# A change to a kernel

A Trainium2 kernel in Tile. Each change is traced through the code before it is run; then its result is given, and at the end why.

## The inputs

From the reference program:

~~~python
kernel_name = 'mk_adj_resnorm_d2_adj_64_6da680'
def setup_inputs(seed: int = 0):
    np.random.seed(seed)
    _w = jnp.asarray
    def _rec_inputs():
        import jax
        import jax.numpy as jnp
        _gk = jax.random.key(seed)
        x = -9.806e-05 + 1 * jax.random.normal(jax.random.fold_in(_gk, 1), (4096, 64), jnp.float32)
        _a = jax.random.bernoulli(jax.random.fold_in(_gk, 2), 0.00390625, (4096, 4096))
        _af = _a.astype(jnp.float32)
        adj = _af
        return x, adj
    x, adj = _rec_inputs()
    def _L0_gnn_setup():
        import jax, jax.numpy as jnp
        import numpy as np
        N, D_IN, D_OUT = (8192, 64, 64)
        MAX_NEIGH = 100
        DECAY = 0.5
        key = jax.random.key(seed)
        k1, k2, k3, k4 = jax.random.split(key, 4)
        stdv = 1.0 / np.sqrt(D_OUT)
        inputs = {'input': jax.random.normal(k1, (N, D_IN), dtype=jnp.float32), 'adj': jax.random.randint(k2, (N, N), 0, 2).astype(jnp.float32), 'weight': jax.random.uniform(k3, (D_IN, D_OUT), minval=-stdv, maxval=stdv, dtype=jnp.float32), 'bias': jax.random.uniform(k4, (D_OUT,), minval=-stdv, maxval=stdv, dtype=jnp.float32)}
        return inputs
    _L0_gnn_all = _L0_gnn_setup()
    _L0_gnn_in = {k: v for k, v in _L0_gnn_all.items() if k in ('weight', 'bias', )}
    del _L0_gnn_all
    def _L1_gnn_setup():
        import jax, jax.numpy as jnp
        import numpy as np
        N, D_IN, D_OUT = (16384, 64, 64)
        AVG_DEG = 32.0
        L2_EPS = 1e-12
        key = jax.random.key(seed)
        kx, ka, kw, kb = jax.random.split(key, 4)
        X = jax.random.normal(kx, (N, D_IN), dtype=jnp.float32)
        adj = (jax.random.uniform(ka, (N, N)) < AVG_DEG / N).astype(jnp.float32)
        bound = 1.0 / np.sqrt(2 * D_IN)
        W = jax.random.uniform(kw, (2 * D_IN, D_OUT), dtype=jnp.float32, minval=-bound, maxval=bound)
        b = jax.random.uniform(kb, (D_OUT,), dtype=jnp.float32, minval=-bound, maxval=bound)
        return {'X': X, 'adj': adj, 'W': W, 'b': b}
    _L1_gnn_all = _L1_gnn_setup()
    _L1_gnn_in = {k: v for k, v in _L1_gnn_all.items() if k in ('W', 'b', )}
    del _L1_gnn_all
    return {
        "x": x,
        "adj": adj,
        "L0_gnn_weight": _L0_gnn_in["weight"],
        "L0_gnn_bias": _L0_gnn_in["bias"],
        "L1_gnn_W": _L1_gnn_in["W"],
        "L1_gnn_b": _L1_gnn_in["b"],
    }
~~~

## The kernel

This version passes the check below.

~~~python
from collections import defaultdict
from contextlib import ExitStack
import concourse.bass as bass
import concourse.tile as tile
from concourse import mybir
from concourse.bass import ts
from concourse._compat import with_exitstack
F32 = mybir.dt.float32
BF16 = mybir.dt.bfloat16
FP16 = mybir.dt.float16
F8 = mybir.dt.float8e4
I16 = mybir.dt.int16
I32 = mybir.dt.int32
AF = mybir.ActivationFunctionType
ALU = mybir.AluOpType
AX = mybir.AxisListType
PE = mybir.EngineType.PE
ACT = mybir.EngineType.Activation
DVE = mybir.EngineType.DVE
POOL = mybir.EngineType.Pool
SP = mybir.EngineType.SP
P = 128
R = 512
TB = R // P
KB = 4
H = P // 2
MAX_NEIGH = 100
STEP = 128.0
W_EXP = 127 - MAX_NEIGH
LO = 2048.0
LN_EPS = 1e-5
L2_EPS = 1e-12
QUOTA = 4
KEPT = 4
@with_exitstack
def adj_resnorm_kernel(
    ctx: ExitStack,
    tc: tile.TileContext,
    x: bass.AP,
    x_pairs: bass.AP,
    adjT: bass.AP,
    w0: bass.AP,
    b0: bass.AP,
    w1: bass.AP,
    b1: bass.AP,
    out: bass.AP,
):
    nc = tc.nc
    D = w0.shape[0]
    NG, NK = adjT.shape[0], adjT.shape[1]
    NB = NK * KB
    NH = 2 * NB
    NS = NG * NK
    PSUM = bass.MemoryType.PSUM
    const = ctx.enter_context(tc.tile_pool(name="const", bufs=1))
    a16p = ctx.enter_context(tc.tile_pool(name="a16", bufs=23))
    a8p = ctx.enter_context(tc.tile_pool(name="a8", bufs=KEPT * (NK - KEPT)))
    wp = ctx.enter_context(tc.tile_pool(name="wp", bufs=2))
    epi = ctx.enter_context(tc.tile_pool(name="epi", bufs=2))
    one = ctx.enter_context(tc.tile_pool(name="one", bufs=3))
    small = ctx.enter_context(tc.tile_pool(name="small", bufs=2))
    ps_v = ctx.enter_context(tc.tile_pool(name="ps_v", bufs=2, space=PSUM))
    ps_a = ctx.enter_context(tc.tile_pool(name="ps_a", bufs=1, space=PSUM))
    ps_m = ctx.enter_context(tc.tile_pool(name="ps_m", bufs=2, space=PSUM))
    ctx.enter_context(tc.manual_schedule(engines={PE, ACT, DVE, POOL, SP}))
    chunks = []
    for g in range(NG):
        n = 1 if g == 0 else 2 if g < 4 else 4
        chunks += [[(g, k) for k in range(k0, k0 - n, -1)] for k0 in range(NK - 1, -1, -n)]
    steps = [s for c in chunks for s in c]
    when = {s: i for i, s in enumerate(steps)}
    A = [[None] * NK for _ in range(NG)]
    loads = iter(steps)
    def load_next(n=1, pieces=1):
        for _ in range(n):
            s = next(loads, None)
            if s is None:
                return
            g, k = s
            a = a16p.tile([P, KB, R], BF16, tag="a16", name=f"a16_{g}_{k}")
            for h in range(pieces):
                qs = slice(h * KB // pieces, (h + 1) * KB // pieces)
                nc.gpsimd.dma_start(out=a[:, qs, :], in_=adjT[g, k][:, qs, :])
            A[g][k] = a
    x1 = const.tile([P, NB, D], F32, name="x1")
    xhl = const.tile([P, NB, 2 * D], FP16, name="xhl")
    x1hl = const.tile([P, NB, 2 * D], FP16, name="x1hl")
    c1 = const.tile([P, NB, D], F32, name="c1")
    xp = c1
    def load_xp(k):
        nc.gpsimd.dma_start(out=xp[:, ts(k, KB), :], in_=x_pairs[:, ts(k, KB), :])
    def load_x(g):
        nc.gpsimd.dma_start(out=x1[:, ts(g, TB), :], in_=x[:, ts(g, TB), :])
    load_next(1, pieces=2)
    dist = epi.tile([P, P], I32, tag="hT", name="dist")
    nc.gpsimd.iota(dist, [[1, P]], base=0, channel_multiplier=-1)
    load_next()
    of_p = epi.tile([P, P], I32, tag="y", name="of_p")
    nc.gpsimd.iota(of_p, [[2, KB], [2 * KB, 16], [1, 2]], base=0, channel_multiplier=-1)
    of_m = epi.tile([P, P], I32, tag="z", name="of_m")
    nc.gpsimd.iota(of_m, [[4, 2], [1, 2], [2 * KB, 16], [2, 2]], base=0, channel_multiplier=-1)
    load_xp(NK - 1)
    for k in range(NK - 2, 2, -1):
        load_next()
        load_xp(k)
    idle = epi.tile([P, R], BF16, tag="near", name="idle")
    nc.vector.memset(idle, 0.0)
    PW = 2 * NK - 2
    pick = const.tile([P, PW + 32], BF16, name="pick")
    nc.vector.memset(pick, 0.0)
    nc.vector.memset(pick[0:H, PW : PW + 1], 1.0)
    nc.vector.memset(pick[H:P, PW + 1 : PW + 2], 1.0)
    ones = const.tile([P, 1], BF16, name="ones")
    nc.vector.memset(ones, 1.0)
    zero = const.tile([P, 1], F32, name="zero")
    nc.vector.memset(zero, 0.0)
    eps_ln = const.tile([P, 1], F32, name="eps_ln")
    nc.vector.memset(eps_ln, LN_EPS)
    ident = const.tile([P, P], F32, name="ident")
    nc.vector.tensor_scalar(ident, dist, 0.0, None, ALU.is_equal)
    has = epi.tile([P, P], BF16, tag="sq", name="has")
    nc.vector.tensor_scalar(has, of_p, 0.0, None, ALU.is_equal)
    past = epi.tile([P, P], BF16, tag="hT", name="past")
    nc.vector.tensor_scalar(past, of_m, 0.0, None, ALU.is_lt)
    mine = const.tile([P, 2 * NK, H], BF16, name="mine")
    for q in range(KB):
        rows = slice(q * 32, (q + 1) * 32)
        one_hot = ident[rows, q * 32 : q * 32 + 2 * NK].unsqueeze(2).to_broadcast([32, 2 * NK, H])
        if q % 2:
            nc.scalar.mul(mine[rows], one_hot, STEP)
        else:
            nc.vector.tensor_scalar(mine[rows], one_hot, STEP, None, ALU.mult)
    tri = const.tile([P, H], BF16, name="tri")
    for c in range(2):
        rows = slice(c * H, (c + 1) * H)
        nc.vector.tensor_scalar(tri[rows], dist[rows, rows], 0.0, -STEP, ALU.is_lt, ALU.mult)
        nc.vector.scalar_tensor_tensor(
            tri[rows], ident[rows, rows], STEP * MAX_NEIGH, tri[rows], ALU.mult, ALU.add
        )
    most = const.tile([P, 1], F32, name="most")
    nc.vector.memset(most, MAX_NEIGH)
    less = const.tile([P, 1], F32, name="less")
    nc.vector.memset(less, -STEP * MAX_NEIGH)
    w0_sb = const.tile([P, D], F32, name="w0_sb")
    wn_sb = const.tile([P, D], F32, name="wn_sb")
    w1_sb = const.tile([D + 1, 2 * D], F32, name="w1_sb")
    b0_sb = const.tile([P, D], F32, name="b0_sb")
    part = {}
    deg = const.tile([P, NB], F32, name="deg")
    least = const.tile([P, NB], F32, name="least")
    power = const.tile([P, 2 * TB], F32, name="power")
    nc.vector.memset(power, -0.5)
    x1T = const.tile([D + 1, R], F32, name="x1T")
    nc.vector.memset(x1T[D : D + 1, :], 1.0)
    def load_weights():
        nc.sync.dma_start(out=w0_sb[0:D, :], in_=w0)
        nc.sync.dma_start(out=w0_sb[D:P, :], in_=w0)
        nc.sync.dma_start(out=b0_sb, in_=b0.partition_broadcast(P))
        nc.sync.dma_start(out=w1_sb[0:D, 0:D], in_=w1[0:D, :])
        nc.sync.dma_start(out=w1_sb[0:D, D : 2 * D], in_=w1[D : 2 * D, :])
        nc.sync.dma_start(out=w1_sb[D : D + 1, 0:D], in_=b1[None, :])
        nc.sync.dma_start(out=wn_sb[0:D, :], in_=w1[D : 2 * D, :])
        nc.sync.dma_start(out=wn_sb[D:P, :], in_=w1[D : 2 * D, :])
    xrs = {}
    def split_x(k):
        bs = ts(k, KB)
        nc.scalar.copy(xhl[:, bs, 0:D], xp[:, bs, :])
        xrs[k] = epi.tile([P, KB, D], F32, tag="z", name=f"xr_{k}")
        nc.gpsimd.tensor_tensor(xrs[k], xp[:, bs, :], xhl[:, bs, 0:D], ALU.subtract)
    def split_x_low(k):
        nc.vector.tensor_scalar(xhl[:, ts(k, KB), D : 2 * D], xrs[k], LO, None, ALU.mult)
    def prepare():
        nc.vector.tensor_scalar(w0_sb[0:D, :], w0_sb[0:D, :], 2.0**W_EXP, None, ALU.mult)
        nc.vector.tensor_scalar(w0_sb[D:P, :], w0_sb[D:P, :], 2.0**W_EXP / LO, None, ALU.mult)
        nc.vector.memset(w1_sb[D : D + 1, D : 2 * D], 0.0)
    def prepare_last():
        nc.vector.tensor_scalar(wn_sb[D:P, :], wn_sb[D:P, :], 1.0 / LO, None, ALU.mult)
    def add_b0(g):
        xs = x1[:, ts(g, TB), :]
        nc.gpsimd.tensor_tensor(xs, xs, b0_sb.unsqueeze(1).to_broadcast([P, TB, D]), ALU.add)
    cnt = {}
    cs = {}
    near = {}
    def count(g, k, first, last):
        if first:
            cnt[g] = ps_m.tile([P, R], F32, tag="m", name=f"cnt_{g}_{k}")
        for q in range(KB):
            nc.tensor.matmul(
                cnt[g][q * 32 : (q + 1) * 32, :],
                lhsT=pick[:, PW - 2 * k : PW - 2 * k + 32],
                rhs=A[g][k][:, q, :],
                start=first,
                stop=last,
            )
        if last:
            new = one.tile([P, R], BF16, tag="cs", name=f"cs_{g}_{k}")
            if g in cs:
                nc.vector.tensor_tensor(new, cnt[g], cs[g], ALU.add)
            else:
                nc.vector.tensor_copy(new, cnt[g])
            cs[g] = new
    def spread(g, k):
        pr = ps_m.tile([P, R], F32, tag="m", name=f"rep_{g}_{k}")
        nc.tensor.matmul(pr, lhsT=further, rhs=cs[g], start=True, stop=True)
        near[g] = epi.tile([P, R], BF16, tag="near", name=f"near_{g}_{k}")
        nc.scalar.activation(near[g], pr, AF.Relu, bias=most, scale=-1.0)
    halves = [slice(0, H), slice(H, P)]
    def weigh(g, k, nr):
        w = wp.tile([P, KB, R], I16, tag="w", name=f"w_{g}_{k}")
        v = [ps_v.tile([P, 2, R], F32, tag="v", name=f"v_{g}_{k}_{i}") for i in range(2)]
        for i in range(2):
            for r in range(2):
                for c in range(2):
                    nc.tensor.matmul(
                        v[i][halves[c], r, :],
                        lhsT=tri[halves[r], :],
                        rhs=A[g][k][halves[r], 2 * i + c, :],
                        start=True,
                        stop=False,
                    )
        for i in range(2):
            for r in range(2):
                rows = slice((2 * i + r) * 32, (2 * i + r + 1) * 32)
                nc.tensor.matmul(
                    v[i][:, r, :],
                    lhsT=mine[rows, 2 * k : 2 * k + 2, :],
                    rhs=nr[rows, :],
                    start=False,
                    stop=True,
                )
        nc.scalar.activation(w[:, 0:2, :], v[0], AF.Relu, bias=less)
        nc.vector.tensor_scalar(w[:, 2:4, :], v[1], -STEP * MAX_NEIGH, 0.0, ALU.add, ALU.max)
        return w
    acc0 = {}
    def gather(g, k, w):
        if k == NK - 1:
            acc0[g] = ps_a.tile([P, R], F32, tag="acc0", name=f"acc0_{g}")
        for q in range(KB):
            b = k * KB + q
            nc.tensor.matmul(
                acc0[g],
                lhsT=xhl[:, b, :],
                rhs=w[:, q, :].bitcast(BF16),
                start=(k, q) == (NK - 1, 0),
                stop=(k, q) == (0, KB - 1),
            )
    def second(acc, g, b, first, last):
        nc.tensor.matmul(acc, lhsT=x1hl[:, b, :], rhs=A[g][b // KB][:, b % KB, :], start=first, stop=last)
    to_keep = [(g, k, h) for g in range(KEPT) for k in range(NK - 1, KEPT - 1, -1) for h in range(2)]
    kept = {}
    def keep_next():
        if not to_keep:
            return
        g, k, h = to_keep.pop(0)
        if h == 0:
            kept[g, k] = a8p.tile([P, KB, R], F8, tag="a8", name=f"a8_{g}_{k}")
        qs = slice(h * KB // 2, (h + 1) * KB // 2)
        nc.scalar.copy(kept[g, k][:, qs, :], A[g][k][:, qs, :], saturate=False)
        if h == 1:
            A[g][k] = kept[g, k]
    jobs = [(0, 0, 2), (1, 0, 2), (2, 0, 2), (3, 0, 3), (2, 2, 4), (0, 2, 4), (1, 2, 4)]
    jobs += [(4, 0, 4), (5, 0, 5), (6, 0, 3)]
    have = {g: 0 for g in range(NG)}
    acc1 = {}
    todo = [(g, b, b == k0 * KB, b == k1 * KB - 1) for g, k0, k1 in jobs for b in range(k0 * KB, k1 * KB)]
    def ready(i, g, b):
        k = b // KB
        return i >= NK * (k + 1) + 6 and i >= when[g, k]
    def evict_part(g):
        acc = acc1.pop(g)
        if g in part:
            nc.vector.tensor_tensor(part[g], acc, part[g], ALU.add)
        else:
            part[g] = const.tile([P, R], F32, name=f"part_{g}")
            nc.vector.tensor_copy(part[g], acc)
    def some_sums(i, n):
        done = None
        while n and todo and done is None and ready(i, todo[0][0], todo[0][1]):
            g, b, first, last = todo.pop(0)
            if first:
                acc1[g] = ps_a.tile([P, R], F32, tag="acc1", name=f"acc_part_{g}_{b}")
            second(acc1[g], g, b, first, last)
            have[g] = b // KB + 1
            n -= 1
            if last:
                done = g
        return done
    ep = {}
    def root_a(v, eps, name):
        s = small.tile([P, v.shape[1]], F32, tag="s", name=f"s_{name}")
        nc.scalar.activation(s, v, AF.Sqrt, bias=eps)
        return s
    def root_b(s, v, eps, name):
        q = small.tile([P, v.shape[1]], F32, tag="q", name=f"q_{name}")
        nc.vector.tensor_tensor(q, s, s, ALU.mult)
        nc.vector.scalar_tensor_tensor(q, q, eps, v, ALU.add, ALU.add)
        r = small.tile([P, v.shape[1]], F32, tag="r", name=f"r_{name}")
        nc.vector.reciprocal(q, q)
        nc.vector.scalar_tensor_tensor(r, s, 2.0, q, ALU.mult, ALU.mult)
        return r
    def root_p(v, eps, name, tag):
        n = v.shape[1]
        r = small.tile([P, n], F32, tag=tag, name=f"{tag}_{name}")
        if eps:
            nc.gpsimd.tensor_scalar(r, v, eps, None, ALU.add)
            v = r
        nc.gpsimd.tensor_tensor(r, v, power[:, 0:n], ALU.pow)
        return r
    def moments(y, name):
        n = y.shape[1]
        st = small.tile([P, n, 6], F32, tag="st", name=f"st_{name}")
        mv = small.tile([P, n, 2], F32, tag="mv", name=f"mv_{name}")
        for t in range(n):
            nc.vector.bn_stats(st[:, t, :], y[:, t, :])
        for t in range(n):
            nc.vector.bn_aggr(mv[:, t, :], st[:, t, :])
        return mv
    def first_hT(g):
        ep["hT", g] = epi.tile([P, R], F32, tag="hT", name=f"hT0_{g}")
        nc.scalar.copy(ep["hT", g], acc0[g])
    def first_pz(g):
        pz = ep["pz", g] = ps_m.tile([P, TB, D + 1], F32, tag="m", name=f"pz0_{g}")
        for t in range(TB):
            nc.tensor.matmul(pz[:, t, 0:D], lhsT=ep["hT", g][:, ts(t, P)], rhs=w0_sb, start=True, stop=True)
        for t in range(TB):
            nc.tensor.matmul(pz[:, t, D : D + 1], lhsT=cs[g][:, ts(t, P)], rhs=ones, start=True, stop=True)
    def first_y(g):
        pz = ep["pz", g]
        y = ep["y", g] = epi.tile([P, TB, D], F32, tag="y", name=f"y0_{g}")
        nc.vector.tensor_tensor(y, pz[:, :, 0:D], x1[:, ts(g, TB), :], ALU.add)
        nc.vector.tensor_scalar(deg[:, ts(g, TB)], pz[:, :, D], 1.0, 1.0, ALU.add, ALU.max)
    def first_mv(g):
        ep["mv", g] = moments(ep["y", g], f"l0_{g}")
    def first_least(g):
        m = least[:, ts(g, TB)]
        nc.vector.tensor_scalar(m, deg[:, ts(g, TB)], L2_EPS, None, ALU.mult)
        nc.vector.tensor_tensor(m, m, m, ALU.mult)
    def first_s(g):
        ep["s", g] = root_a(ep["mv", g][:, :, 1], eps_ln, f"l0_{g}")
    def first_r(g):
        ep["r", g] = root_b(ep["s", g], ep["mv", g][:, :, 1], eps_ln, f"l0_{g}")
    def first_x1(g):
        mv, y, r = ep["mv", g], ep["y", g], ep["r", g]
        for t in range(TB):
            nc.vector.tensor_scalar(
                x1[:, g * TB + t, :], y[:, t, :], mv[:, t, 0:1], r[:, t : t + 1], ALU.subtract, ALU.mult
            )
    def first_hi(g):
        nc.scalar.copy(x1hl[:, ts(g, TB), 0:D], x1[:, ts(g, TB), :])
    def first_xl(g):
        xl = ep["xl", g] = epi.tile([P, TB, D], F32, tag="z", name=f"xl_{g}")
        nc.vector.tensor_tensor(xl, x1[:, ts(g, TB), :], x1hl[:, ts(g, TB), 0:D], ALU.subtract)
    def first_lo(g):
        nc.scalar.mul(x1hl[:, ts(g, TB), D : 2 * D], ep["xl", g], LO)
    def first_px(g):
        px = ep["px", g] = ps_m.tile([D, R], F32, tag="m", name=f"px_{g}")
        for t in range(TB):
            nc.tensor.transpose(px[:, ts(t, P)], x1[:, g * TB + t, :], ident)
    def first_x1T(g):
        nc.scalar.copy(x1T[0:D, :], ep["px", g])
    def first_pu(g):
        pu = ep["pu", g] = ps_m.tile([P, TB, 2 * D], F32, tag="m", name=f"pu_{g}")
        for t in range(TB):
            nc.tensor.matmul(pu[:, t, :], lhsT=x1T[:, ts(t, P)], rhs=w1_sb, start=True, stop=True)
    def first_c1(g):
        pu = ep["pu", g]
        t1 = epi.tile([P, TB, D], F32, tag="sq", name=f"t1_{g}")
        nc.vector.tensor_tensor(t1, pu[:, :, 0:D], deg[:, ts(g, TB)].unsqueeze(2).to_broadcast([P, TB, D]), ALU.mult)
        nc.vector.tensor_tensor(c1[:, ts(g, TB), :], pu[:, :, D : 2 * D], t1, ALU.add)
    hooks = defaultdict(list)
    def at(i, engine, fn, *args):
        hooks[i, engine].append((fn, args))
    def run(i, engine):
        for fn, args in hooks.pop((i, engine), []):
            fn(*args)
    for k in range(NK):
        i = when[0, k]
        at(i, POOL, split_x, k)
        at(i, DVE, split_x_low, k)
    at(NK - 2, DVE, prepare)
    at(2 * NK + 2, DVE, prepare_last)
    for g in range(NG):
        at(NK * g + 3, POOL, load_x, g)
        at(NK * g + 7, POOL, add_b0, g)
    for g in range(NG - 1):
        i = NK * (g + 1)
        at(i + 1, ACT, first_hT, g)
        at(i + 1, PE, first_pz, g)
        at(i + 2, DVE, first_y, g)
        at(i + 2, DVE, first_mv, g)
        at(i + 3, "ACT, late", first_s, g)
        at(i + 4, DVE, first_r, g)
        at(i + 4, DVE, first_x1, g)
        at(i + 5, ACT, first_hi, g)
        at(i + 5, DVE, first_xl, g)
        at(i + 5, PE, first_px, g)
        at(i + 6, ACT, first_lo, g)
        at(i + 6, ACT, first_x1T, g)
        at(i + 6, PE, first_pu, g)
        at(i + 6, DVE, first_least, g)
        at(i + 8, DVE, first_c1, g)
    pi = ps_m.tile([P, R], F32, tag="m", name="pi")
    for i in range(12):
        nc.tensor.matmul(pi, lhsT=idle[:, 0:P], rhs=idle, start=True, stop=True)
    pf = ps_m.tile([P, P], F32, tag="m", name="pf")
    nc.tensor.matmul(pf, lhsT=has[0:NH, :], rhs=past[0:NH, :], start=True, stop=True)
    further = const.tile([P, P], BF16, name="further")
    nc.vector.tensor_copy(further, pf)
    count(0, NK - 1, True, True)
    nc.vector.memset(w0_sb, 0.0)
    load_weights()
    spread(0, NK - 1)
    held = None
    for c, chunk in enumerate(chunks):
        ahead = chunks[c + 1] if c + 1 < len(chunks) else []
        n, m = len(chunk), len(ahead)
        shares = [ahead[i * m // n : (i + 1) * m // n] for i in range(n)]
        for i in range(0, n - 1, 2):
            shares[i : i + 2] = [shares[i] + shares[i + 1], []]
        nr = near[chunk[0][0]]
        for (g, k), share in zip(chunk, shares):
            i = when[g, k]
            run(i, ACT)
            run(i, POOL)
            load_next()
            if i < 3:
                load_xp(2 - i)
            w = weigh(g, k, nr) if i == 0 else None
            for s in share:
                count(*s, s == ahead[0], s == ahead[-1])
            w = w or weigh(g, k, nr)
            run(i, "ACT, late")
            done = some_sums(i, QUOTA)
            if share and share[-1] == ahead[-1]:
                spread(*ahead[-1])
            if i >= NK:
                keep_next()
            if held is not None:
                gather(*held)
            held = (g, k, w)
            run(i, PE)
            run(i, DVE)
            if done is not None:
                evict_part(done)
    assert not todo
    L = NG - 1
    acc = {}
    a_half, b_half = slice(0, R // 2), slice(R // 2, R)
    def own(g, b0, b1):
        for b in range(b0, b1):
            second(acc[g], g, b, b == have[g] * KB, b == NB - 1)
    def own_half(rows, b0, b1):
        for b in range(b0, b1):
            nc.tensor.matmul(
                acc[L, rows.start],
                lhsT=x1hl[:, b, :],
                rhs=A[L][b // KB][:, b % KB, rows],
                start=b == 0,
                stop=b == NB - 1,
            )
    def last_hT(g):
        ep["hT", g] = epi.tile([P, R], F32, tag="hT", name=f"hT1_{g}")
        if g in part:
            nc.vector.tensor_tensor(ep["hT", g], acc[g], part[g], ALU.add)
        else:
            nc.scalar.copy(ep["hT", g], acc[g])
    def half_hT(rows):
        if rows.start == 0:
            ep["hT", L] = epi.tile([P, R], F32, tag="hT", name=f"hT1_{L}")
        nc.scalar.copy(ep["hT", L][:, rows], acc[L, rows.start])
    def unit(*slabs):
        return "_".join(map(str, slabs)), [g * TB + t for g in slabs for t in range(TB)]
    def half_unit(h):
        return f"{L}{'ab'[h]}", [L * TB + 2 * h, L * TB + 2 * h + 1]
    def spans(bs):
        for t in range(0, len(bs), TB):
            n = min(TB, len(bs) - t)
            yield slice(t, t + n), slice(bs[t], bs[t] + n)
    def last_pz(u):
        name, bs = u
        pz = ep["pz1", name] = ps_m.tile([P, len(bs), D], F32, tag="m", name=f"pz1_{name}")
        for t, b in enumerate(bs):
            h = ep["hT", b // TB]
            nc.tensor.matmul(pz[:, t, :], lhsT=h[:, ts(b % TB, P)], rhs=wn_sb, start=True, stop=True)
    def last_z(u):
        name, bs = u
        z = ep["z", name] = epi.tile([P, len(bs), D], F32, tag="z", name=f"z_{name}")
        for t, c in spans(bs):
            nc.vector.tensor_tensor(z[:, t, :], ep["pz1", name][:, t, :], c1[:, c, :], ALU.add)
    def last_sq(u, on_act):
        name, bs = u
        z = ep["z", name]
        sq = ep["sq", name] = epi.tile([P, len(bs), D], F32, tag="sq", name=f"sq_{name}")
        if on_act:
            nc.scalar.activation(sq, z, AF.Relu)
            nc.scalar.activation(sq, sq, AF.Square)
        else:
            nc.vector.scalar_tensor_tensor(sq, z, 0.0, z, ALU.max, ALU.mult)
    def last_ss(u):
        name, bs = u
        ss = ep["ss", name] = small.tile([P, len(bs)], F32, tag="ss", name=f"ss_{name}")
        nc.vector.tensor_reduce(ss, ep["sq", name], AX.X, ALU.add)
        for t, c in spans(bs):
            nc.vector.tensor_tensor(ss[:, t], ss[:, t], least[:, c], ALU.max)
    def last_rn(u, on_pool):
        name, bs = u
        ss = ep["ss", name]
        if on_pool:
            ep["rn", name] = root_p(ss, None, name, "rn")
        else:
            ep["rn", name] = root_b(root_a(ss, zero, f"n_{name}"), ss, zero, f"n_{name}")
    def last_y(u, on_pool):
        name, bs = u
        n = len(bs)
        y = ep["y1", name] = epi.tile([P, n, D], F32, tag="y", name=f"y1_{name}")
        rn = ep["rn", name].unsqueeze(2).to_broadcast([P, n, D])
        nc.vector.scalar_tensor_tensor(y, ep["z", name], 0.0, rn, ALU.max, ALU.mult)
        engine = nc.gpsimd if on_pool else nc.vector
        for t, c in spans(bs):
            engine.tensor_tensor(y[:, t, :], y[:, t, :], x1[:, c, :], ALU.add)
    def last_mv(u):
        name, bs = u
        ep["mv1", name] = moments(ep["y1", name], f"l1_{name}")
    def last_r(u, on_pool):
        name, bs = u
        mv = ep["mv1", name]
        if not on_pool:
            s1 = root_a(mv[:, :, 1], eps_ln, f"l1_{name}")
            ep["r1", name] = root_b(s1, mv[:, :, 1], eps_ln, f"l1_{name}")
            return
        r = ep["r1", name] = root_p(mv[:, :, 1], LN_EPS, name, "r1")
        off = ep["off", name] = small.tile([P, len(bs)], F32, tag="off", name=f"off_{name}")
        nc.gpsimd.tensor_tensor(off, mv[:, :, 0], r, ALU.mult)
        nc.gpsimd.tensor_scalar(off, off, -1.0, None, ALU.mult)
    def last_o(u, on_act):
        name, bs = u
        y, mv, r = ep["y1", name], ep["mv1", name], ep["r1", name]
        o = wp.tile([P, len(bs), D], F32, tag="w", name=f"o_{name}")
        for t in range(len(bs)):
            if on_act:
                off = ep["off", name]
                nc.scalar.activation(
                    o[:, t, :], y[:, t, :], AF.Identity, bias=off[:, t : t + 1], scale=r[:, t : t + 1]
                )
            else:
                nc.vector.tensor_scalar(
                    o[:, t, :], y[:, t, :], mv[:, t, 0:1], r[:, t : t + 1], ALU.subtract, ALU.mult
                )
        for t, c in spans(bs):
            g, c0 = divmod(c.start, TB)
            nc.sync.dma_start(out=out[g][:, c0 : c0 + c.stop - c.start, :], in_=o[:, t, :])
    gather(*held)
    run(NS, DVE)
    first_hT(L)
    va = ps_v.tile([P, 2, R], F32, tag="v", name="va")
    vb = ps_v.tile([P, 2, R], F32, tag="v", name="vb")
    def acc_of(g, tag, rows=R, name=None):
        return ps_a.tile([P, rows], F32, tag=tag, name=f"acc_right_{name or g}")
    acc.update({5: va[:, 0, :], 2: vb[:, 0, :], 1: va[:, 1, :], 4: vb[:, 1, :]})
    acc[0] = acc_of(0, "acc1")
    last = L * KB
    own(5, 20, 24)
    first_pz(L)
    first_y(L)
    first_mv(L)
    first_s(L)
    first_r(L)
    first_x1(L)
    first_hi(L)
    first_xl(L)
    first_lo(L)
    first_least(L)
    own(5, 24, last)
    own(2, 16, last)
    first_px(L)
    first_x1T(L)
    own(0, 16, 24)
    own(5, last, NB)
    last_hT(5)
    own(2, last, NB)
    last_hT(2)
    first_pu(L)
    first_c1(L)
    u = unit(5, 2)
    last_pz(u)
    own(0, 24, NB)
    last_z(u)
    last_sq(u, True)
    last_hT(0)
    last_ss(u)
    last_rn(u, True)
    own(1, 16, NB)
    last_hT(1)
    last_y(u, True)
    own(4, 16, 24)
    v = unit(0, 1)
    last_pz(v)
    own(4, 24, NB)
    last_mv(u)
    last_r(u, True)
    last_z(v)
    last_sq(v, True)
    last_hT(4)
    last_ss(v)
    last_rn(v, True)
    last_o(u, True)
    acc[3] = acc_of(3, "acc0")
    own(3, 12, NB)
    last_y(v, True)
    last_hT(3)
    acc[6] = acc_of(6, "acc1")
    own(6, 12, 20)
    u = unit(4, 3)
    last_pz(u)
    last_mv(v)
    last_r(v, True)
    last_z(u)
    last_sq(u, True)
    last_o(v, True)
    own(6, 20, NB)
    last_ss(u)
    last_rn(u, True)
    last_hT(6)
    acc[L, 0] = acc_of(L, "acc0", R // 2, "7a")
    own_half(a_half, 0, NB // 4)
    v = unit(6)
    last_pz(v)
    own_half(a_half, NB // 4, NB)
    last_z(v)
    last_sq(v, False)
    last_y(u, True)
    last_ss(v)
    last_rn(v, True)
    half_hT(a_half)
    acc[L, R // 2] = acc_of(L, "acc1", R // 2, "7b")
    own_half(b_half, 0, NB // 2)
    last_y(v, False)
    last_mv(u)
    last_r(u, True)
    last_o(u, True)
    u, w = half_unit(0), half_unit(1)
    last_pz(u)
    own_half(b_half, NB // 2, NB)
    last_mv(v)
    last_r(v, True)
    last_z(u)
    last_sq(u, False)
    last_ss(u)
    last_rn(u, True)
    half_hT(b_half)
    last_pz(w)
    last_o(v, True)
    last_y(u, False)
    last_z(w)
    last_sq(w, False)
    last_ss(w)
    last_mv(u)
    last_r(u, True)
    last_rn(w, False)
    last_y(w, False)
    last_o(u, True)
    last_mv(w)
    last_r(w, False)
    last_o(w, False)
_INS = ["x", "x_pairs", "adjT", "L0_gnn_weight", "L0_gnn_bias", "L1_gnn_W", "L1_gnn_b"]
def kernel(**inputs):
    import numpy as np
    import concourse.bacc as bacc
    from concourse.bass_utils import run_bass_kernel_spmd
    n, d = inputs["x"].shape
    arrays = dict(inputs)
    a = np.asarray(arrays.pop("adj")).reshape(n // R, R, n // (KB * P), KB, P)
    arrays["adjT"] = a.transpose(0, 2, 4, 3, 1)
    v = np.asarray(inputs["x"])
    arrays["x"] = v.reshape(n // P, P, d).transpose(1, 0, 2)
    v = v.reshape(n // (2 * P), 2, 2, P // 2, d)
    arrays["x_pairs"] = v.transpose(1, 3, 0, 2, 4).reshape(P, n // P, d)
    nc = bacc.Bacc("TRN2", target_bir_lowering=False, num_devices=1)
    sent, args = {}, []
    for name in _INS:
        v = np.ascontiguousarray(arrays[name])
        sent[f"in_{name}_dram"] = v
        args.append(nc.dram_tensor(f"in_{name}_dram", v.shape, mybir.dt.from_np(v.dtype), kind="ExternalInput").ap())
    args.append(nc.dram_tensor("out_0_dram", (n // R, P, TB, d), F32, kind="ExternalOutput").ap())
    with tile.TileContext(nc) as tc:
        adj_resnorm_kernel(tc, *args)
    r = run_bass_kernel_spmd(nc, [sent], core_ids=[0])
    o = r.results[0]["out_0_dram"]
    return np.ascontiguousarray(o.transpose(0, 2, 1, 3)).reshape(n, d)
~~~

## The check

Each version is built for the chip and then run in the instruction-level simulator with its race detector on. The run must end, and the outputs must be finite and agree with the reference within bounds. A version can fail by a data race, a semaphore race, a deadlock, NaN or inf, wrong values, a read of memory that it has not written, or a refusal by the build. The simulator fills memory that was never written with NaN and refuses most reads of bytes that still belong to an earlier tile. Tile gives a tile its slot at its first write; tiles of one tag take their slots in the order in which the code first writes them, while other ready work may be reordered; a deadlock over slots is found when the kernel is built.

## Change 1, to the kernel above

~~~diff
--- before.py
+++ after.py
@@ -65,8 +65,11 @@
     ctx.enter_context(tc.manual_schedule(engines={PE, ACT, DVE, POOL, SP}))
     chunks = []
     for g in range(NG):
-        n = 1 if g == 0 else 2 if g < 4 else 4
-        chunks += [[(g, k) for k in range(k0, k0 - n, -1)] for k0 in range(NK - 1, -1, -n)]
+        sizes = {0: [1] * 8, 1: [1] * 4 + [2] * 2, 2: [2] * 4, 3: [2] * 4}.get(g, [4] * 2)
+        k = NK
+        for n in sizes:
+            chunks.append([(g, k - 1 - i) for i in range(n)])
+            k -= n
     steps = [s for c in chunks for s in c]
     when = {s: i for i, s in enumerate(steps)}
     A = [[None] * NK for _ in range(NG)]
@@ -122,6 +125,7 @@
     nc.vector.tensor_scalar(has, of_p, 0.0, None, ALU.is_equal)
     past = epi.tile([P, P], BF16, tag="hT", name="past")
     nc.vector.tensor_scalar(past, of_m, 0.0, None, ALU.is_lt)
+    nc.scalar.activation(zero, zero, AF.Sqrt)
     mine = const.tile([P, 2 * NK, H], BF16, name="mine")
     for q in range(KB):
         rows = slice(q * 32, (q + 1) * 32)
@@ -143,22 +147,28 @@
     nc.vector.memset(less, -STEP * MAX_NEIGH)
     w0_sb = const.tile([P, D], F32, name="w0_sb")
     wn_sb = const.tile([P, D], F32, name="wn_sb")
-    w1_sb = const.tile([D + 1, 2 * D], F32, name="w1_sb")
+    w1_sb = const.tile([P, 2 * D], F32, name="w1_sb")
+    w1_parts = const.tile([P, 3, 2 * D], BF16, name="w1_parts")
+    b1_parts = const.tile([P, TB, D], BF16, name="b1_parts")
+    nc.vector.memset(b1_parts, 0.0)
     b0_sb = const.tile([P, D], F32, name="b0_sb")
+    b1_sb = epi.tile([P, D], F32, tag="y", name="b1_sb")
     part = {}
     deg = const.tile([P, NB], F32, name="deg")
     least = const.tile([P, NB], F32, name="least")
     power = const.tile([P, 2 * TB], F32, name="power")
     nc.vector.memset(power, -0.5)
-    x1T = const.tile([D + 1, R], F32, name="x1T")
-    nc.vector.memset(x1T[D : D + 1, :], 1.0)
+    x1T = const.tile([P, R], FP16, name="x1T")
+    ident16 = const.tile([P, P], FP16, name="ident16")
+    nc.vector.tensor_copy(ident16, ident)
     def load_weights():
         nc.sync.dma_start(out=w0_sb[0:D, :], in_=w0)
         nc.sync.dma_start(out=w0_sb[D:P, :], in_=w0)
         nc.sync.dma_start(out=b0_sb, in_=b0.partition_broadcast(P))
-        nc.sync.dma_start(out=w1_sb[0:D, 0:D], in_=w1[0:D, :])
-        nc.sync.dma_start(out=w1_sb[0:D, D : 2 * D], in_=w1[D : 2 * D, :])
-        nc.sync.dma_start(out=w1_sb[D : D + 1, 0:D], in_=b1[None, :])
+        for h in range(2):
+            for c in range(2):
+                nc.sync.dma_start(out=w1_sb[h * D : (h + 1) * D, c * D : (c + 1) * D], in_=w1[c * D : (c + 1) * D, :])
+        nc.sync.dma_start(out=b1_sb, in_=b1.partition_broadcast(P))
         nc.sync.dma_start(out=wn_sb[0:D, :], in_=w1[D : 2 * D, :])
         nc.sync.dma_start(out=wn_sb[D:P, :], in_=w1[D : 2 * D, :])
     xrs = {}
@@ -172,9 +182,22 @@
     def prepare():
         nc.vector.tensor_scalar(w0_sb[0:D, :], w0_sb[0:D, :], 2.0**W_EXP, None, ALU.mult)
         nc.vector.tensor_scalar(w0_sb[D:P, :], w0_sb[D:P, :], 2.0**W_EXP / LO, None, ALU.mult)
-        nc.vector.memset(w1_sb[D : D + 1, D : 2 * D], 0.0)
     def prepare_last():
         nc.vector.tensor_scalar(wn_sb[D:P, :], wn_sb[D:P, :], 1.0 / LO, None, ALU.mult)
+        nc.vector.tensor_scalar(w1_sb[D:P, :], w1_sb[D:P, :], 1.0 / LO, None, ALU.mult)
+        for j in range(3):
+            nc.vector.tensor_copy(w1_parts[:, j, :], w1_sb)
+            if j < 2:
+                nc.vector.tensor_tensor(w1_sb, w1_sb, w1_parts[:, j, :], ALU.subtract)
+    def prepare_b1():
+        for j in range(3):
+            nc.vector.tensor_copy(
+                b1_parts[j * 32 : j * 32 + 1], b1_sb[j * 32 : j * 32 + 1].unsqueeze(1).to_broadcast([1, TB, D])
+            )
+            if j < 2:
+                high = epi.tile([P, D], BF16, tag="sq", name=f"b1_high_{j}")
+                nc.vector.tensor_copy(high, b1_sb)
+                nc.vector.tensor_tensor(b1_sb, b1_sb, high, ALU.subtract)
     def add_b0(g):
         xs = x1[:, ts(g, TB), :]
         nc.gpsimd.tensor_tensor(xs, xs, b0_sb.unsqueeze(1).to_broadcast([P, TB, D]), ALU.add)
@@ -248,14 +271,17 @@
         nc.tensor.matmul(acc, lhsT=x1hl[:, b, :], rhs=A[g][b // KB][:, b % KB, :], start=first, stop=last)
     to_keep = [(g, k, h) for g in range(KEPT) for k in range(NK - 1, KEPT - 1, -1) for h in range(2)]
     kept = {}
-    def keep_next():
+    def keep_next(i):
         if not to_keep:
             return
         g, k, h = to_keep.pop(0)
         if h == 0:
             kept[g, k] = a8p.tile([P, KB, R], F8, tag="a8", name=f"a8_{g}_{k}")
         qs = slice(h * KB // 2, (h + 1) * KB // 2)
-        nc.scalar.copy(kept[g, k][:, qs, :], A[g][k][:, qs, :], saturate=False)
+        if i % 4 == 3:
+            nc.vector.tensor_copy(kept[g, k][:, qs, :], A[g][k][:, qs, :], saturate=False)
+        else:
+            nc.scalar.copy(kept[g, k][:, qs, :], A[g][k][:, qs, :], saturate=False)
         if h == 1:
             A[g][k] = kept[g, k]
     jobs = [(0, 0, 2), (1, 0, 2), (2, 0, 2), (3, 0, 3), (2, 2, 4), (0, 2, 4), (1, 2, 4)]
@@ -265,7 +291,7 @@
     todo = [(g, b, b == k0 * KB, b == k1 * KB - 1) for g, k0, k1 in jobs for b in range(k0 * KB, k1 * KB)]
     def ready(i, g, b):
         k = b // KB
-        return i >= NK * (k + 1) + 6 and i >= when[g, k]
+        return i >= NK * (k + 1) + 7 and i >= when[g, k]
     def evict_part(g):
         acc = acc1.pop(g)
         if g in part:
@@ -306,10 +332,11 @@
             v = r
         nc.gpsimd.tensor_tensor(r, v, power[:, 0:n], ALU.pow)
         return r
-    def moments(y, name):
+    def moments(y, name, mv=None):
         n = y.shape[1]
         st = small.tile([P, n, 6], F32, tag="st", name=f"st_{name}")
-        mv = small.tile([P, n, 2], F32, tag="mv", name=f"mv_{name}")
+        if mv is None:
+            mv = small.tile([P, n, 2], F32, tag="mv", name=f"mv_{name}")
         for t in range(n):
             nc.vector.bn_stats(st[:, t, :], y[:, t, :])
         for t in range(n):
@@ -353,15 +380,19 @@
     def first_lo(g):
         nc.scalar.mul(x1hl[:, ts(g, TB), D : 2 * D], ep["xl", g], LO)
     def first_px(g):
-        px = ep["px", g] = ps_m.tile([D, R], F32, tag="m", name=f"px_{g}")
+        px = ep["px", g] = ps_m.tile([P, R], FP16, tag="m", name=f"px_{g}")
         for t in range(TB):
-            nc.tensor.transpose(px[:, ts(t, P)], x1[:, g * TB + t, :], ident)
+            nc.tensor.transpose(px[:, ts(t, P)], x1hl[:, g * TB + t, :], ident16)
     def first_x1T(g):
-        nc.scalar.copy(x1T[0:D, :], ep["px", g])
+        nc.scalar.copy(x1T, ep["px", g])
     def first_pu(g):
         pu = ep["pu", g] = ps_m.tile([P, TB, 2 * D], F32, tag="m", name=f"pu_{g}")
+        nc.tensor.matmul(pu[:, :, 0:D], lhsT=ones.to_broadcast([P, P]), rhs=b1_parts, start=True, stop=False)
         for t in range(TB):
-            nc.tensor.matmul(pu[:, t, :], lhsT=x1T[:, ts(t, P)], rhs=w1_sb, start=True, stop=True)
+            for j in range(3):
+                nc.tensor.matmul(
+                    pu[:, t, :], lhsT=x1T[:, ts(t, P)], rhs=w1_parts[:, j, :], start=False, stop=(t, j) == (TB - 1, 2)
+                )
     def first_c1(g):
         pu = ep["pu", g]
         t1 = epi.tile([P, TB, D], F32, tag="sq", name=f"t1_{g}")
@@ -378,13 +409,13 @@
         at(i, POOL, split_x, k)
         at(i, DVE, split_x_low, k)
     at(NK - 2, DVE, prepare)
-    at(2 * NK + 2, DVE, prepare_last)
+    at(NK - 1, DVE, prepare_last)
+    at(NK, DVE, prepare_b1)
     for g in range(NG):
         at(NK * g + 3, POOL, load_x, g)
         at(NK * g + 7, POOL, add_b0, g)
     for g in range(NG - 1):
         i = NK * (g + 1)
-        at(i + 1, ACT, first_hT, g)
         at(i + 1, PE, first_pz, g)
         at(i + 2, DVE, first_y, g)
         at(i + 2, DVE, first_mv, g)
@@ -393,10 +424,10 @@
         at(i + 4, DVE, first_x1, g)
         at(i + 5, ACT, first_hi, g)
         at(i + 5, DVE, first_xl, g)
-        at(i + 5, PE, first_px, g)
         at(i + 6, ACT, first_lo, g)
-        at(i + 6, ACT, first_x1T, g)
-        at(i + 6, PE, first_pu, g)
+        at(i + 6, PE, first_px, g)
+        at(i + 7, ACT, first_x1T, g)
+        at(i + 7, PE, first_pu, g)
         at(i + 6, DVE, first_least, g)
         at(i + 8, DVE, first_c1, g)
     pi = ps_m.tile([P, R], F32, tag="m", name="pi")
@@ -433,11 +464,13 @@
             done = some_sums(i, QUOTA)
             if share and share[-1] == ahead[-1]:
                 spread(*ahead[-1])
-            if i >= NK:
-                keep_next()
+            if i > NK and i % NK:
+                keep_next(i)
             if held is not None:
                 gather(*held)
             held = (g, k, w)
+            if g > 0 and k == NK - 1:
+                first_hT(g - 1)
             run(i, PE)
             run(i, DVE)
             if done is not None:
@@ -509,36 +542,49 @@
             ep["rn", name] = root_p(ss, None, name, "rn")
         else:
             ep["rn", name] = root_b(root_a(ss, zero, f"n_{name}"), ss, zero, f"n_{name}")
-    def last_y(u, on_pool):
+    def last_y(u, on_pool, y=None):
         name, bs = u
         n = len(bs)
-        y = ep["y1", name] = epi.tile([P, n, D], F32, tag="y", name=f"y1_{name}")
+        if y is None:
+            y = epi.tile([P, n, D], F32, tag="y", name=f"y1_{name}")
+        ep["y1", name] = y
         rn = ep["rn", name].unsqueeze(2).to_broadcast([P, n, D])
         nc.vector.scalar_tensor_tensor(y, ep["z", name], 0.0, rn, ALU.max, ALU.mult)
         engine = nc.gpsimd if on_pool else nc.vector
         for t, c in spans(bs):
             engine.tensor_tensor(y[:, t, :], y[:, t, :], x1[:, c, :], ALU.add)
-    def last_mv(u):
-        name, bs = u
-        ep["mv1", name] = moments(ep["y1", name], f"l1_{name}")
+    def last_mv(u, mv=None):
+        name, bs = u
+        ep["mv1", name] = moments(ep["y1", name], f"l1_{name}", mv)
+    def last_s(u):
+        name, bs = u
+        ep["s1", name] = root_a(ep["mv1", name][:, :, 1], eps_ln, f"l1_{name}")
+    def offset(u, engine):
+        name, bs = u
+        mv, r = ep["mv1", name], ep["r1", name]
+        off = ep["off", name] = small.tile([P, len(bs)], F32, tag="off", name=f"off_{name}")
+        if engine is nc.vector:
+            engine.scalar_tensor_tensor(off, mv[:, :, 0], -1.0, r, ALU.mult, ALU.mult)
+        else:
+            engine.tensor_tensor(off, mv[:, :, 0], r, ALU.mult)
+            engine.tensor_scalar(off, off, -1.0, None, ALU.mult)
     def last_r(u, on_pool):
         name, bs = u
-        mv = ep["mv1", name]
-        if not on_pool:
-            s1 = root_a(mv[:, :, 1], eps_ln, f"l1_{name}")
-            ep["r1", name] = root_b(s1, mv[:, :, 1], eps_ln, f"l1_{name}")
-            return
-        r = ep["r1", name] = root_p(mv[:, :, 1], LN_EPS, name, "r1")
-        off = ep["off", name] = small.tile([P, len(bs)], F32, tag="off", name=f"off_{name}")
-        nc.gpsimd.tensor_tensor(off, mv[:, :, 0], r, ALU.mult)
-        nc.gpsimd.tensor_scalar(off, off, -1.0, None, ALU.mult)
-    def last_o(u, on_act):
-        name, bs = u
-        y, mv, r = ep["y1", name], ep["mv1", name], ep["r1", name]
-        o = wp.tile([P, len(bs), D], F32, tag="w", name=f"o_{name}")
-        for t in range(len(bs)):
+        v = ep["mv1", name][:, :, 1]
+        if on_pool:
+            ep["r1", name] = root_p(v, LN_EPS, name, "r1")
+            offset(u, nc.gpsimd)
+        else:
+            ep["r1", name] = root_b(ep["s1", name], v, eps_ln, f"l1_{name}")
+            offset(u, nc.vector)
+    def last_o(u, t0, t1, on_act=True):
+        name, bs = u
+        y, mv, r, off = ep["y1", name], ep["mv1", name], ep["r1", name], ep["off", name]
+        if t0 == 0:
+            ep["o", name] = wp.tile([P, len(bs), D], F32, tag="w", name=f"o_{name}")
+        o = ep["o", name]
+        for t in range(t0, t1):
             if on_act:
-                off = ep["off", name]
                 nc.scalar.activation(
                     o[:, t, :], y[:, t, :], AF.Identity, bias=off[:, t : t + 1], scale=r[:, t : t + 1]
                 )
@@ -546,9 +592,11 @@
                 nc.vector.tensor_scalar(
                     o[:, t, :], y[:, t, :], mv[:, t, 0:1], r[:, t : t + 1], ALU.subtract, ALU.mult
                 )
+    def store(u):
+        name, bs = u
         for t, c in spans(bs):
             g, c0 = divmod(c.start, TB)
-            nc.sync.dma_start(out=out[g][:, c0 : c0 + c.stop - c.start, :], in_=o[:, t, :])
+            nc.sync.dma_start(out=out[g][:, c0 : c0 + c.stop - c.start, :], in_=ep["o", name][:, t, :])
     gather(*held)
     run(NS, DVE)
     first_hT(L)
@@ -572,9 +620,10 @@
     first_least(L)
     own(5, 24, last)
     own(2, 16, last)
+    own(0, 16, 20)
     first_px(L)
     first_x1T(L)
-    own(0, 16, 24)
+    own(0, 20, 24)
     own(5, last, NB)
     last_hT(5)
     own(2, last, NB)
@@ -603,7 +652,8 @@
     last_hT(4)
     last_ss(v)
     last_rn(v, True)
-    last_o(u, True)
+    last_o(u, 0, 8)
+    store(u)
     acc[3] = acc_of(3, "acc0")
     own(3, 12, NB)
     last_y(v, True)
@@ -616,7 +666,8 @@
     last_r(v, True)
     last_z(u)
     last_sq(u, True)
-    last_o(v, True)
+    last_o(v, 0, 8)
+    store(v)
     own(6, 20, NB)
     last_ss(u)
     last_rn(u, True)
@@ -626,42 +677,51 @@
     v = unit(6)
     last_pz(v)
     own_half(a_half, NB // 4, NB)
+    last_y(u, True)
     last_z(v)
     last_sq(v, False)
-    last_y(u, True)
     last_ss(v)
     last_rn(v, True)
     half_hT(a_half)
     acc[L, R // 2] = acc_of(L, "acc1", R // 2, "7b")
     own_half(b_half, 0, NB // 2)
-    last_y(v, False)
     last_mv(u)
-    last_r(u, True)
-    last_o(u, True)
-    u, w = half_unit(0), half_unit(1)
-    last_pz(u)
+    last_s(u)
+    last_y(v, True)
+    wa, wb = half_unit(0), half_unit(1)
+    w = unit(L)
+    last_pz(wa)
     own_half(b_half, NB // 2, NB)
+    last_r(u, False)
+    last_o(u, 0, 2)
+    last_z(wa)
+    last_sq(wa, False)
+    last_ss(wa)
+    last_rn(wa, True)
+    half_hT(b_half)
+    last_pz(wb)
+    last_o(u, 2, 6)
     last_mv(v)
     last_r(v, True)
-    last_z(u)
-    last_sq(u, False)
-    last_ss(u)
-    last_rn(u, True)
-    half_hT(b_half)
-    last_pz(w)
-    last_o(v, True)
-    last_y(u, False)
-    last_z(w)
-    last_sq(w, False)
-    last_ss(w)
-    last_mv(u)
-    last_r(u, True)
-    last_rn(w, False)
-    last_y(w, False)
-    last_o(u, True)
-    last_mv(w)
+    y = ep["y1", w[0]] = epi.tile([P, TB, D], F32, tag="y", name="y1_7")
+    mv = ep["mv1", w[0]] = small.tile([P, TB, 2], F32, tag="mv", name="mv_7")
+    last_y(wa, True, y[:, 0:2, :])
+    last_z(wb)
+    last_sq(wb, False)
+    last_ss(wb)
+    last_mv(wa, mv[:, 0:2, :])
+    last_rn(wb, False)
+    last_o(u, 6, 8)
+    store(u)
+    last_o(v, 0, 4)
+    store(v)
+    last_y(wb, False, y[:, 2:4, :])
+    last_mv(wb, mv[:, 2:4, :])
+    last_s(w)
     last_r(w, False)
-    last_o(w, False)
+    last_o(w, 0, 2)
+    last_o(w, 2, 4, on_act=False)
+    store(w)
 _INS = ["x", "x_pairs", "adjT", "L0_gnn_weight", "L0_gnn_bias", "L1_gnn_W", "L1_gnn_b"]
 def kernel(**inputs):
     import numpy as np
~~~

### Trace

1. Hunks in order.
 - `chunks`: group 1 becomes four chunks of 1 and two of 2.
 - Early in-place Sqrt on `zero`.
 - `w1_sb` [128,128], `w1_parts`, `b1_parts`, `b1_sb` (epi tag `y`), fp16 `x1T`, `ident16`; new weight DMAs.
 - `prepare_last` splits w1 and `prepare_b1` splits b1 (tag `sq`).
 - `keep_next(i)` uses DVE when i%4==3; `ready` +7; `moments` takes an `mv`.
 - `first_px` fp16 transposes; `first_pu` one bias matmul plus 12 matmuls in one bank.
 - Hook times move; `first_hT` follows the gather; keeps skip multiples of 8.
 - Tail: `last_y`/`last_mv` accept tiles, `last_s`, `offset`, `last_o` in pieces, `store`; order rewritten, one shared `y1_7` and `mv_7`.

2. Shapes: NG=NK=8, NB=32, NS=64. Group 1 covers k=7,6,5,4,(3,2),(1,0), so `steps` is unchanged. The `cs` tag has 3 slots. At step 8 the live tiles are the final cs_0, cs_1_7 and cs_1_6. At step 9 cs_1_5 takes cs_1_7's slot, whose spread (step 7) and add (step 8) are past. `first_pz(0)` at 9 frees cs_0 for step 10. Closed.

3. Space, in bytes per partition.
 - Four large const tiles 32768; seven `part` tiles 14336; other const, rounded to 32 each, 7328.
 - a16 23·4096 = 94208; a8 16·2048 = 32768; wp 8192.
 - epi 2·(2048·4+1024) = 18432; one 3072; small 2·480 = 960.
 - The sum is 212064. The Trainium skill's SBUF page gives about 208 KiB usable, 212992 bytes. The sum fits, with some hundreds of bytes to spare.

4. Does the slower keeping starve a16? Halves run at 9,10,11,...,15,17,..., so (0,7) is freed at 10, (0,4) at 17, (1,7) at 19, (3,4) at 44. Sums free (0,0) at 15, (0,1) at 23, (1,0) at 24, (3,0) at 31, (4,0) at 44, (5,4) at 52, (6,0) at 55. Load n is issued at step n-6 and needs release number n-22. First trips: n=23 at step 17, release 1 at 10. Middle: n=45 at 39, release 23 at 37. Last: n=63 at 57, release 41 at 55. Each release precedes its load. `todo` empties at step 57. Closed.

5. Bias and `pu`. `b1_parts` is zeroed in full, then rows 0, 32 and 64 hold three bf16 parts. `ones.to_broadcast([P, P])` makes the product the column sum, which is b1. `start=True` clears the bank's bits on all four quadrants and sets columns 0:D. The later `start=False` matmuls add there and overwrite columns D:2D on j=0, as the skill's PSUM page states. Rows D:P of w1 are divided by LO to match the scaled low halves. Mixed fp16/bf16 operands already occur in `gather`. The values hold.

6. `first_px`: each fp16 transpose writes 128 adjacent 2-byte elements, aligned pairs, legal. `first_lo` is queued on ACT at i+6 and the transpose follows on PE, so both halves of `x1hl` are written. `first_x1T` reads px at i+7 and `first_pu` follows.

7. Tag `y` early: of_p, b1_sb, y0_0. b1_sb is last read at step 8 and y0_0 is written at 10 in of_p's slot. Tag `sq`: has, high_0, high_1, t1_0; `has` ends at the `pf` matmul. Tag `m`: px at the end of step 14, pu at the end of 15, and px is drained at the start of 15; the next count uses px's slot. `first_hT(g-1)` follows the last gather of g-1 and precedes acc0 of g, written one step later. No cycle there.

8. `tensor_copy(..., saturate=False)` on DVE: the builder's signature is not shown, so nothing is concluded.

9. Tail, tag `y`, `epi` with `bufs=2`. First writes in order, after `y0_7`: y1_5_2, y1_0_1, y1_4_3, y1_6, y1_7. y1_5_2 ends at `last_o(u, 0, 8)` and y1_0_1 at `last_o(v, 0, 8)`, both before the next two tiles are written. So y1_4_3 and y1_6 fill the two slots.

10. What frees a slot for y1_7? Its first write is the DVE `scalar_tensor_tensor` inside `last_y(wa, True, y[:, 0:2, :])`. At that place only `last_o(u, 0, 2)` and `last_o(u, 2, 6)` have been issued for y1_4_3. Its last readers are in `last_o(u, 6, 8)`, further down. y1_6 is read by `last_o(v, 0, 4)`, further still. Neither slot is free by earlier code.

11. Can the later reader run while DVE waits? `last_o(u, 6, 8)` is ACT work. Before it on ACT stands `last_rn(wb, False)`, which calls `root_a(ss, zero, ...)`, a ScalarE Sqrt reading `ss_7b`. `ss_7b` is written by DVE in `last_ss(wb)`, after `last_z(wb)` and `last_sq(wb, False)`, all behind the blocked `last_y(wa)` on DVE. The context enters `tc.manual_schedule` with both ACT and DVE named, which reads as code order kept on each; the skill's PSUM page also states that the ScalarE and VectorE queues are strict FIFO.

12. The cycle: DVE first write of y1_7 waits for ACT `last_o(u, 6, 8)`; that stands behind the ACT Sqrt of ss_7b; the Sqrt waits for DVE `last_ss(wb)`; that stands behind the first write of y1_7. In the old tail `last_o(u)` of unit 4_3 and `last_o(v)` of unit 6 both came before `last_y` of the half unit, so no such loop existed.

13. Other tail tags: `mv_7` takes mv of 4_3, whose last reader is `offset(u, nc.vector)`, already issued. `r` holds r_l1_4_3 plus one new tile. `off_7` and `o_7` come after the readers of unit 4_3. These close.

14. Weighing: the values, PSUM groups and a16 slots hold, and space fits narrowly. The slot cycle on tag `y` is independent of timing if code order is kept on ACT and DVE. The only escape is a scheduler that breaks code order on ACT or DVE, such as one that moves `last_o(u, 6, 8)` ahead of the Sqrt, which the manual schedule argues against. The forecast is a deadlock over slots, likely reported at build.

Verdict before the run: it deadlocks (chance of passing: 6 in 100).

### Result

The version deadlocked.

~~~text
DeadlockException: Deadlock detected!
Tile y1_7_3329 (needed by I-3331, InstTensorScalarPtr from kernel.py::552) is waiting for a slot of tag 'y' of pool 'epi' (bufs=2); all of that tag's slots are held by y1_4_3_3211, y1_6_3263.
If the tiles on a line above must be live at the same time, raise bufs= for their tag or give some of them another tag.
  line 745, in kernel: with tile.TileContext(nc) as tc:
~~~

## Trying a fix

Steps 9 to 12 found this: `y1_7_3329`, needed by `I-3331`, waits for tag `y` (`bufs=2`), held by `y1_4_3_3211` and `y1_6_3263`. The new tile needs a slot free by then. Tag `near` fits: 1024 bytes each, last read by `weigh`.

~~~diff
--- before.py
+++ after.py
@@ -704,5 +704,5 @@
     last_mv(v)
     last_r(v, True)
-    y = ep["y1", w[0]] = epi.tile([P, TB, D], F32, tag="y", name="y1_7")
+    y = ep["y1", w[0]] = epi.tile([P, TB, D], F32, tag="near", name="y1_7")
     mv = ep["mv1", w[0]] = small.tile([P, TB, 2], F32, tag="mv", name="mv_7")
     last_y(wa, True, y[:, 0:2, :])
~~~

Four rows of 64 fp32 values fill exactly 1024 bytes, so space does not grow. `r_l1_7`, `off_7` and `o_7` can take the slots that `last_o(u, 6, 8)` and its store free, both issued earlier. The remaining risk is a hidden fault in the new fp16 transposes, the bias group or the values. Chance of passing: 86 in 100.

The patched version stopped with an error in the simulator.

~~~text
RuntimeError: I-857: start=False matmul into pu_0_855 accumulates into some of its elements and overwrites others (their has_written bits differ): an earlier matmul of the group wrote a different footprint
~~~

### A second try, on top of the first

The run shows the slot fault gone, and a second fault that it hid. `I-857` is a `start=False` matmul into `pu_0_855`. Change 1's bias matmul writes only `pu[:, :, 0:D]`, so after its clear the bits stand on columns 0:D of each block alone. The first x1 matmul covers all 2·D columns of a block: half adds, half overwrites, which the simulator refuses. Step 5 relied on that mix. The bias must cover the footprint of the matmuls that follow. Giving `b1_parts` 2·D columns, with zeros in D:2·D, supplies it. One complete group per block, closed before the next opens, follows `first_pz`. The four copies of the bias then serve no purpose, so the tile shrinks from 512 to 256 bytes.

~~~diff
--- before.py
+++ after.py
@@ -150,5 +150,5 @@
     w1_sb = const.tile([P, 2 * D], F32, name="w1_sb")
     w1_parts = const.tile([P, 3, 2 * D], BF16, name="w1_parts")
-    b1_parts = const.tile([P, TB, D], BF16, name="b1_parts")
+    b1_parts = const.tile([P, 2 * D], BF16, name="b1_parts")
     nc.vector.memset(b1_parts, 0.0)
     b0_sb = const.tile([P, D], F32, name="b0_sb")
@@ -193,5 +193,5 @@
         for j in range(3):
             nc.vector.tensor_copy(
-                b1_parts[j * 32 : j * 32 + 1], b1_sb[j * 32 : j * 32 + 1].unsqueeze(1).to_broadcast([1, TB, D])
+                b1_parts[j * 32 : j * 32 + 1, 0:D], b1_sb[j * 32 : j * 32 + 1, :]
             )
             if j < 2:
@@ -388,9 +388,9 @@
     def first_pu(g):
         pu = ep["pu", g] = ps_m.tile([P, TB, 2 * D], F32, tag="m", name=f"pu_{g}")
-        nc.tensor.matmul(pu[:, :, 0:D], lhsT=ones.to_broadcast([P, P]), rhs=b1_parts, start=True, stop=False)
         for t in range(TB):
+            nc.tensor.matmul(pu[:, t, :], lhsT=ones.to_broadcast([P, P]), rhs=b1_parts, start=True, stop=False)
             for j in range(3):
                 nc.tensor.matmul(
-                    pu[:, t, :], lhsT=x1T[:, ts(t, P)], rhs=w1_parts[:, j, :], start=False, stop=(t, j) == (TB - 1, 2)
+                    pu[:, t, :], lhsT=x1T[:, ts(t, P)], rhs=w1_parts[:, j, :], start=False, stop=j == 2
                 )
     def first_c1(g):
~~~

In each block the bias matmul sets the bits of all 128 columns, and the three that follow add to exactly those. The next block's start clears bits only, and the finished block is not accumulated again. Columns D:2·D gain zero. Space falls by 256 bytes, at the price of three more matmuls in each `first_pu`. What remains unseen is the later simulation: values from the split operands and the rewritten tail. Chance of passing: 87 in 100.

The patched version passed the check.

The run confirms the check only; nothing ran on a chip. The slot fault is cured without added order. In "The bias must cover the footprint", "must" is false: a bias matmul issued after the full-width ones would meet only set bits, if only the bank's first matmul had `start=True`. By the PSUM rule the old mix already gives right sums, so this part satisfies only the checker. It gives up the single bias matmul; the `stop` change was not tested alone.

## Why change 1 failed

The first fault follows the rule in its message: a tile's first write waits until a slot of its tag is free. Before the change, `last_o(u, True)` and `last_o(v, True)` both preceded the half unit's `last_y`, so both readers were queued ahead of the write. The path through the Sqrt is read from the code, not from the message.

The second fault has a rule of its own, from the second message, which is the simulator's: in this kernel's groups a `start=False` matmul may not add to some of its elements and overwrite others. Before the change, each matmul of `first_pu` was a group by itself with `start=True`, so no bits were mixed. The Trainium skill's PSUM page describes the chip: element by element it adds where the bit is set and overwrites where it is clear.

On a chip. The build stops while the instructions are being ordered, so no program exists and nothing reaches a chip.

The trace in hindsight. The deadlock forecast was right, by the right cause, and steps 9 to 12 decided it. Step 13 leaves out a tile in "`r` holds r_l1_4_3 plus one new tile": two follow, r_n_7b and r_l1_7, and the second is written after `last_o(u, 6, 8)`, so the tag still closes. Step 5 gives the chip's rule for the bits rightly, but here the check refuses a matmul that meets both kinds, so step 14's "PSUM groups" did not hold for the check. The space total of 212064 bytes and the release counts of step 4 recount correctly. Step 8 left `saturate=False` on DVE open; the patched version keeps it and passes. The deadlock supports step 11's reading of `manual_schedule`.

To carry over. When a reordered tail delays the last reads of tiles past the first write of a new tile of the same tag, count the holders against `bufs`, and check whether those reads stand behind work that needs the blocked engine. In an accumulation group like this kernel's, check too that each later matmul meets bits that are all set or all clear: here the simulator refused a mix even where the chip's sums would be right.
